# Sync-engine loads of source indices and edge attributes moved one loop body ahead, with padded DRAM arrays

A Trainium2 kernel in raw Bass, reviewed for correctness before it was run.

## The reference

~~~python
import numpy as np
import jax
import jax.numpy as jnp
def _softmax(x, axis=-1):
    return jax.nn.softmax(x, axis=axis)
def _gelu(x):
    return jax.nn.gelu(x, approximate=True)
def _silu(x):
    return jax.nn.silu(x)
def _sigmoid(x):
    return jax.nn.sigmoid(x)
def _layernorm(x, axis=-1, eps=1e-05):
    m = jnp.mean(x, axis=axis, keepdims=True)
    v = jnp.var(x, axis=axis, keepdims=True)
    return (x - m) / jnp.sqrt(v + eps)
def _scatter_add(tgt, idx, src, axis=0):
    return tgt.at[idx].add(src)
def _segment_sum(src, seg, n):
    return jax.ops.segment_sum(src, seg, n)
kernel_name = 'mk_gnn_resnorm_d1_gnn_r32_a475a3'
def setup_inputs(seed: int=0):
    np.random.seed(seed)
    _w = jnp.asarray
    def _rec_inputs():
        import jax
        import jax.numpy as jnp
        _gk = jax.random.key(seed)
        x = -0.000202 + 1 * jax.random.normal(jax.random.fold_in(_gk, 1), (3125, 128), jnp.float32)
        _s = jax.random.randint(jax.random.fold_in(_gk, 2), (25000,), 0, 3125, jnp.int32)
        _d = jax.random.randint(jax.random.fold_in(_gk, 3), (25000,), 0, 3125, jnp.int32)
        _loop = jnp.arange(3125, dtype=jnp.int32)
        src = jnp.concatenate([_s, _d, _loop])
        dst = jnp.concatenate([_d, _s, _loop])
        _o = jnp.argsort(dst, stable=True)
        src = src[_o]
        dst = dst[_o]
        edge_attr_64 = 0.000189758 + 1.00013 * jax.random.normal(jax.random.fold_in(_gk, 11), (53125, 64), jnp.float32)
        return (x, src, dst, edge_attr_64)
    x, src, dst, edge_attr_64 = _rec_inputs()
    def _L0_gnn_setup():
        import jax, jax.numpy as jnp
        import numpy as np
        N_NODES = 50000
        N_EDGES = 25000
        IN_CH = 128
        HID = 128
        EDGE_DIM = 64
        N_LAYERS = 3
        BN_EPS = 1e-05
        LN_EPS = 1e-05
        def _layer_norm(x, g, b):
            mu = jnp.mean(x, axis=-1, keepdims=True)
            var = jnp.mean(jnp.square(x - mu), axis=-1, keepdims=True)
            return (x - mu) * jax.lax.rsqrt(var + LN_EPS) * g + b
        key = jax.random.key(seed)
        ks = jax.random.split(key, 16)
        s = 1.0 / np.sqrt(HID)
        inp = {'feature_vector': jax.random.normal(ks[0], (N_NODES, IN_CH), jnp.float32), 'adj_index': jax.random.randint(ks[1], (2, N_EDGES), 0, N_NODES, jnp.int64) if jax.config.jax_enable_x64 else jax.random.randint(ks[1], (2, N_EDGES), 0, N_NODES, jnp.int32), 'edge_vector': jax.random.normal(ks[2], (N_EDGES, EDGE_DIM), jnp.float32), 'eps': jnp.zeros((N_LAYERS,), jnp.float32), 'edge_W': jax.random.normal(ks[3], (N_LAYERS, EDGE_DIM, IN_CH), jnp.float32) * (1.0 / np.sqrt(EDGE_DIM)), 'edge_b': jnp.zeros((N_LAYERS, IN_CH), jnp.float32), 'W1': jax.random.normal(ks[4], (N_LAYERS, IN_CH, HID), jnp.float32) * s, 'b1': jnp.zeros((N_LAYERS, HID), jnp.float32), 'bn_g': jnp.ones((N_LAYERS, HID), jnp.float32), 'bn_b': jnp.zeros((N_LAYERS, HID), jnp.float32), 'bn_mean': jnp.zeros((N_LAYERS, HID), jnp.float32), 'bn_var': jnp.ones((N_LAYERS, HID), jnp.float32), 'W2': jax.random.normal(ks[5], (N_LAYERS, HID, HID), jnp.float32) * s, 'b2': jnp.zeros((N_LAYERS, HID), jnp.float32), 'ln_g': jnp.ones((HID,), jnp.float32), 'ln_b': jnp.zeros((HID,), jnp.float32)}
        return inp
    _L0_gnn_all = _L0_gnn_setup()
    _L0_gnn_in = {k: v for k, v in _L0_gnn_all.items() if k in ('eps', 'edge_W', 'edge_b', 'W1', 'b1', 'bn_g', 'bn_b', 'bn_mean', 'bn_var', 'W2', 'b2', 'ln_g', 'ln_b')}
    del _L0_gnn_all
    return {'x': x, 'src': src, 'dst': dst, 'edge_attr_64': edge_attr_64, 'L0_gnn_eps': _L0_gnn_in['eps'], 'L0_gnn_edge_W': _L0_gnn_in['edge_W'], 'L0_gnn_edge_b': _L0_gnn_in['edge_b'], 'L0_gnn_W1': _L0_gnn_in['W1'], 'L0_gnn_b1': _L0_gnn_in['b1'], 'L0_gnn_bn_g': _L0_gnn_in['bn_g'], 'L0_gnn_bn_b': _L0_gnn_in['bn_b'], 'L0_gnn_bn_mean': _L0_gnn_in['bn_mean'], 'L0_gnn_bn_var': _L0_gnn_in['bn_var'], 'L0_gnn_W2': _L0_gnn_in['W2'], 'L0_gnn_b2': _L0_gnn_in['b2'], 'L0_gnn_ln_g': _L0_gnn_in['ln_g'], 'L0_gnn_ln_b': _L0_gnn_in['ln_b']}
def reference(x, src, dst, edge_attr_64, L0_gnn_eps, L0_gnn_edge_W, L0_gnn_edge_b, L0_gnn_W1, L0_gnn_b1, L0_gnn_bn_g, L0_gnn_bn_b, L0_gnn_bn_mean, L0_gnn_bn_var, L0_gnn_W2, L0_gnn_b2, L0_gnn_ln_g, L0_gnn_ln_b):
    import jax
    import jax.numpy as jnp
    def _L0_gnn_ref(feature_vector, adj_index, edge_vector, eps, edge_W, edge_b, W1, b1, bn_g, bn_b, bn_mean, bn_var, W2, b2, ln_g, ln_b):
        import jax, jax.numpy as jnp
        import numpy as np
        N_NODES = 50000
        N_EDGES = 25000
        IN_CH = 128
        HID = 128
        EDGE_DIM = 64
        N_LAYERS = 3
        BN_EPS = 1e-05
        LN_EPS = 1e-05
        def _layer_norm(x, g, b):
            mu = jnp.mean(x, axis=-1, keepdims=True)
            var = jnp.mean(jnp.square(x - mu), axis=-1, keepdims=True)
            return (x - mu) * jax.lax.rsqrt(var + LN_EPS) * g + b
        src, dst = (adj_index[0], adj_index[1])
        n = feature_vector.shape[0]
        x = feature_vector
        for k in range(N_LAYERS):
            e = edge_vector @ edge_W[k] + edge_b[k]
            msg = jax.nn.relu(x[src] + e)
            agg = jax.ops.segment_sum(msg, dst, num_segments=n)
            z = (1.0 + eps[k]) * x + agg
            h = z @ W1[k] + b1[k]
            h = (h - bn_mean[k]) * jax.lax.rsqrt(bn_var[k] + BN_EPS) * bn_g[k] + bn_b[k]
            h = jax.nn.relu(h)
            x = h @ W2[k] + b2[k]
            x = jax.nn.relu(_layer_norm(x, ln_g, ln_b))
        return x
    edge_index = jnp.stack([src, dst])
    x = _layernorm(x + _L0_gnn_ref(x, edge_index, edge_attr_64, L0_gnn_eps, L0_gnn_edge_W, L0_gnn_edge_b, L0_gnn_W1, L0_gnn_b1, L0_gnn_bn_g, L0_gnn_bn_b, L0_gnn_bn_mean, L0_gnn_bn_var, L0_gnn_W2, L0_gnn_b2, L0_gnn_ln_g, L0_gnn_ln_b), axis=-1)
    return x
_drawn_inputs = setup_inputs
def setup_inputs(seed=0):
    import zlib
    import numpy as np
    out = dict(_drawn_inputs(seed))
    spreads = {'L0_gnn_eps': (0.0, 2.0),
     'L0_gnn_edge_b': (0.0, 0.1),
     'L0_gnn_b1': (0.0, 0.8),
     'L0_gnn_bn_g': (1.0, 0.2),
     'L0_gnn_bn_b': (0.0, 2.0),
     'L0_gnn_bn_mean': (0.0, 0.8),
     'L0_gnn_bn_var': (1.0, 0.2),
     'L0_gnn_b2': (0.0, 0.8),
     'L0_gnn_ln_g': (1.0, 0.2),
     'L0_gnn_ln_b': (0.0, 0.1)}
    factors = {}
    for name, (base, spread) in spreads.items():
        noise = np.random.default_rng([zlib.crc32(name.encode()), seed]).standard_normal(out[name].shape)
        drawn = base * np.exp(spread * noise) if base else spread * noise
        out[name] = jnp.asarray(drawn.astype(out[name].dtype))
    for name, factor in factors.items():
        out[name] = (out[name] * factor).astype(out[name].dtype)
    return out
~~~

## The kernel before

This version passed the check below.

Parts that the change does not touch are left out, as marked.

~~~python
import concourse.bass as bass
from concourse import mybir
from contextlib import ExitStack
NODES, FEAT, EDGE_FEAT, LAYERS, EDGES = 3125, 128, 64, 3, 53125
EPS = 1e-5
P = 128
BANK_COLS = 512
QUAD = 4
SLOTS = 8
MIXED = SLOTS - 1
BLOCK_QUADS = 4
BLOCK_TILES = QUAD * BLOCK_QUADS
BLOCKS_IN_BODY = SLOTS // BLOCK_QUADS
BODY_TILES = QUAD * SLOTS
BODIES = -(-EDGES // (P * BODY_TILES))
EDGE_TILES = BODIES * BODY_TILES
EDGES_PAD = EDGE_TILES * P
QUADS = EDGE_TILES // QUAD
BLOCKS = EDGE_TILES // BLOCK_TILES
NODE_TILE = -(-NODES // BLOCKS)
NODE_TILES = BLOCKS
NODES_PAD = NODE_TILES * NODE_TILE
WINDOW = 64
OVERLAP = BANK_COLS - NODE_TILE
GROUP = BANK_COLS // FEAT
GROUPS = -(-NODE_TILES // GROUP)
GROUP_COLS = GROUP * NODE_TILE
X_PARTS = 3
B2_PARTS = 3
TENSOR_TILES = 2
MIXED_POOL = QUAD - TENSOR_TILES
HOTS = 3 if TENSOR_TILES == 3 else 2
PLACES = {3: [("tile", 0), ("tile", 1), ("tile", 2), ("quad", MIXED)],
          2: [("tile", 0), None, ("tile", 1), ("quad", MIXED)]}[TENSOR_TILES]
USES = [u for u in (("quad", 0), ("quad", 1), ("quad", 2), PLACES[0], ("quad", 3), PLACES[1],
                    ("quad", 4), PLACES[2], ("quad", 5), PLACES[3], ("quad", 6)) if u]
NUSES = len(USES)
E_BANKS = 4
ORDER = [0, 1, 2, 3, 4, 5, 7, 6]
FIRST_ROWS = 2 * TENSOR_TILES * P
VECS = 6
def use(l, i, kind, n):
    return (l * BODIES + i) * NUSES + (USES.index((kind, n)) + 1)
def turn(l, i, k):
    return (l * BODIES + i) * SLOTS + (ORDER.index(k) + 1)
def node(l, t):
    return l * NODE_TILES + t + 1
def build(nc, x, attr, src, src_rows_in, dst, dst_first, edge_w, vecs, w1, w2, b2, ln_g, ln_b, tables, out):
    f32, i32, bf16 = mybir.dt.float32, mybir.dt.int32, mybir.dt.bfloat16
    ALU, ACT, AX = mybir.AluOpType, mybir.ActivationFunctionType, mybir.AxisListType
    NT = NODE_TILE
    with ExitStack() as ctx:
        def sb(name, shape, dt=f32):
            return ctx.enter_context(nc.sbuf_tensor(name, shape, dt))
        def sem(name):
            return ctx.enter_context(nc.semaphore(name))
# ... lines 57 to 71 left out
        hT_all = x_rest[:, :, :].rearrange("p t d -> p (t d)")[:, 0:NODES_PAD]
        we = sb("we", [EDGE_FEAT + 1, LAYERS, FEAT])
        w1_all = sb("w1_all", [P, LAYERS, FEAT])
        w1_cur = sb("w1_cur", [P, FEAT])
# ... lines 76 to 91 left out
        ident = sb("ident", [P, P])
        attr_t = sb("attr_t", [EDGE_FEAT + 1, BLOCKS_IN_BODY, BLOCK_TILES * P])
        src_t = sb("src_t", [P, BLOCKS_IN_BODY, BLOCK_TILES], i32)
        rows = sb("rows", [P, SLOTS, QUAD, FEAT])
        pre = sb("pre", [P, 4, QUAD * FEAT])
        msg = sb("msg", [P, 4, QUAD * FEAT])
        onehot = sb("onehot", [P, 4, QUAD, WINDOW])
        src_rows = sb("src_rows", [P, (BODIES + 1) * TENSOR_TILES * P], i32)
        src_hot = sb("src_hot", [NT, HOTS, NODE_TILES, P], bf16)
        node_i = sb("node_i", [P, NODE_TILES], i32)
# ... lines 102 to 109 left out
        dst_rel = sb("dst_rel", [P, EDGE_TILES])
        base_i = sb("base_i", [P, QUADS], i32)
        col_f = sb("col_f", [P, QUADS])
        col_i = sb("col_i", [P, QUADS], i32)
        ends = sb("ends", [P, 4])
        misfits = sb("misfits", [P, 4])
# ... lines 116 to 118 left out
        ps = ctx.enter_context(nc.psum_tensor("ps", [P, 8 * BANK_COLS], f32))
        def bank(b, n=BANK_COLS):
            return ps[:, b * BANK_COLS:b * BANK_COLS + n]
        def e_bank(kind, n):
            return bank(USES.index((kind, n)) % E_BANKS)
        def z_bank(h):
            return bank(E_BANKS + h)
        def zh_cols(h, second):
            return bank(6)[:, second * 256 + h * P:second * 256 + h * P + NT]
        def y_cols(h):
            return ps[0:NT, 7 * BANK_COLS + h * FEAT:7 * BANK_COLS + (h + 1) * FEAT]
        def buffer(k):
            return 3 if k == MIXED else k % 3
        x_loaded = sem("x_loaded")
        edges_loaded = sem("edges_loaded")
        rows_loaded = sem("rows_loaded")
        more_rows_loaded = sem("more_rows_loaded")
        weights_loaded = sem("weights_loaded")
        attr_loaded = [sem(f"attr_loaded{n}") for n in range(BLOCKS_IN_BODY)]
        src_loaded = [sem(f"src_loaded{n}") for n in range(BLOCKS_IN_BODY)]
        ident_zero = sem("ident_zero")
        iota_made = sem("iota_made")
        misfit_ready = sem("misfit_ready")
        misfit_sum = sem("misfit_sum")
        flag_ready = sem("flag_ready")
        eps_ready = sem("eps_ready")
        bn_std_ready = sem("bn_std_ready")
        tables_ready = sem("tables_ready")
        gathered = [sem(f"gathered{n}") for n in range(SLOTS)]
        bank_filled = sem("bank_filled")
        bank_taken = sem("bank_taken")
        hot_ready = sem("hot_ready")
        part_ready = [sem(f"part_ready{n}") for n in range(X_PARTS)]
        rest_ready = sem("rest_ready")
        msg_ready = sem("msg_ready")
        onehot_ready = sem("onehot_ready")
        segment_done = sem("segment_done")
        flushed = sem("flushed")
        w1_ready = sem("w1_ready")
        x_eps_ready = sem("x_eps_ready")
        xT_ready = sem("xT_ready")
        z_ready = sem("z_ready")
        h_ready = sem("h_ready")
        hT_ready = sem("hT_ready")
        y_ready = sem("y_ready")
        stats_ready = sem("stats_ready")
        var_ready = sem("var_ready")
        std_ready = sem("std_ready")
        rstd_ready = sem("rstd_ready")
        norm_ready = sem("norm_ready")
        x_ready = sem("x_ready")
        table_ready = sem("table_ready")
        dve_step = sem("dve_step")
        last_var = sem("last_var")
        last_std = sem("last_std")
        out_ready = sem("out_ready")
        out_stored = sem("out_stored")
        g_filled = sem("g_filled")
        g_taken = sem("g_taken")
        g_msg = sem("g_msg")
        g_hot = sem("g_hot")
        g_used = sem("g_used")
        g_layer = sem("g_layer")
        g_step = sem("g_step")
        waits_passed = {name: sem(f"waits_passed_{name}") for name in ("pool", "act", "dve", "pe")}
        block = ctx.enter_context(nc.Block())
        def wait_alone(eng, name, semaphore, value):
            eng.wait_ge(semaphore, value)
            eng.sem_inc(waits_passed[name], 1)
        def one(array, l):
            return array[:, bass.ds(l, 1), :].rearrange("p a d -> p (a d)")
        def groups():
            return [slice(g * GROUP, min((g + 1) * GROUP, NODE_TILES)) for g in range(GROUPS)]
        @block.sync
        def _(sp):
            sp.dma_start(dst_i[:, :], dst).then_inc(edges_loaded, 16)
            sp.dma_start(first_i[:, :], dst_first).then_inc(edges_loaded, 16)
            sp.dma_start(src_rows[:, 0:FIRST_ROWS], src_rows_in[:, 0:FIRST_ROWS]).then_inc(rows_loaded, 16)
            def load_src(i, n):
                sp.dma_start(src_t[:, n, :], src[bass.ds((i * BLOCKS_IN_BODY + n) * P, P), :]).then_inc(src_loaded[n], 16)
            def load_attr(i, n):
                sp.dma_start(attr_t[0:EDGE_FEAT, n, :],
                             attr[bass.ds((i * BLOCKS_IN_BODY + n) * EDGE_FEAT, EDGE_FEAT), :]).then_inc(attr_loaded[n], 16)
            sp.wait_ge(flag_ready, 1)
            general = sp.value_load(flag[0:1, 0:1])
            with sp.If(general == 0):
                with sp.Fori(0, LAYERS) as l:
                    with sp.Fori(0, BODIES) as i:
                        for n in range(BLOCKS_IN_BODY):
                            sp.wait_ge(bank_taken, use(l, i, "quad", min((n + 1) * BLOCK_QUADS, MIXED) - 1))
                            load_src(i, n)
                            sp.wait_ge(bank_filled, use(l, i, "quad", min((n + 1) * BLOCK_QUADS, MIXED) - 1))
                            load_attr(i, n)
            with sp.Else():
                with sp.Fori(0, LAYERS) as l:
                    with sp.Fori(0, BODIES) as i:
                        for n in range(BLOCKS_IN_BODY):
                            q = l * QUADS + i * SLOTS + (n + 1) * BLOCK_QUADS
                            sp.wait_ge(g_taken, q)
                            load_src(i, n)
                            load_attr(i, n)
            for g, ts in enumerate(groups()):
                sp.wait_ge(out_ready, g + 1)
                sp.dma_start(out[ts.start * NT:ts.stop * NT, :].rearrange("(t p) d -> p t d", p=NT),
                             result[:, ts, :]).then_inc(out_stored, 16)
            sp.wait_ge(out_stored, 16 * GROUPS)
        @block.gpsimd
        def _(pool):
            def gather(source, k, tiles=QUAD):
                for j in range(tiles):
                    c = (k % BLOCK_QUADS) * QUAD + j
                    pool.indirect_dma_start(
                        rows[:, k, j, :], None, source,
                        bass.IndirectOffsetOnAxis(ap=src_t[:, k // BLOCK_QUADS, c:c + 1], axis=0),
                    ).then_inc(gathered[k], 16)
            nc.gpsimd.iota(base_i[:, :], pattern=[[-NT, BLOCKS], [0, BLOCK_QUADS]], base=NT,
                           channel_multiplier=0).then_inc(iota_made, 1)
            nc.gpsimd.iota(iota_i[:, :], pattern=[[1, BANK_COLS]], base=0, channel_multiplier=0).then_inc(iota_made, 1)
            nc.gpsimd.iota(node_i[:, :], pattern=[[NT, NODE_TILES]], base=0, channel_multiplier=1).then_inc(iota_made, 1)
            nc.gpsimd.memset(ident[:, :], 0.0).then_inc(ident_zero, 1)
            pool.wait_ge(ident_zero, 1)
            nc.gpsimd.affine_select(out=ident[:, :], in_=ident[:, :], compare_op=ALU.not_equal, fill=1.0,
                                    base=0, pattern=[[-1, P]], channel_multiplier=1).then_inc(iota_made, 1)
            pool.wait_ge(flag_ready, 1)
            general = pool.value_load(flag[0:1, 0:1])
            for l, source in enumerate([x] + tables):
                with pool.If(general == 0):
                    if l >= 1:
                        pool.wait_ge(table_ready, 16 * NODE_TILES * l)
                    with pool.Fori(0, BODIES) as i:
                        for k in ORDER:
                            if k % BLOCK_QUADS == 0:
                                pool.wait_ge(src_loaded[k // BLOCK_QUADS], (i + (1 + l * BODIES)) * 16)
                            wait_alone(pool, "pool", bank_taken, use(l, i, "quad", k))
                            gather(source, k, MIXED_POOL if k == MIXED else QUAD)
                with pool.Else():
                    if l >= 1:
                        pool.wait_ge(table_ready, 16 * l)
                    with pool.Fori(0, BODIES) as i:
                        for k in range(SLOTS):
                            if k % BLOCK_QUADS == 0:
                                pool.wait_ge(src_loaded[k // BLOCK_QUADS], (i + (1 + l * BODIES)) * 16)
                            wait_alone(pool, "pool", g_taken, i * SLOTS + (l * QUADS + k + 1))
                            gather(source, k)
        @block.scalar
        def _(act):
            act.dma_start(x_in[:, :, :], x[0:NODES_PAD, :].rearrange("(t p) d -> p t d", p=NT)).then_inc(x_loaded, 16)
            for to, of in ((we, edge_w), (vec, vecs), (w1_all, w1), (w2_all, w2), (b2_rows, b2)):
                act.dma_start(to[:, :, :], of).then_inc(weights_loaded, 16)
            for to, of in ((g_rows, ln_g), (b_rows, ln_b)):
                act.dma_start(to[:, :], of).then_inc(weights_loaded, 16)
            act.dma_start(src_rows[:, FIRST_ROWS:], src_rows_in[:, FIRST_ROWS:]).then_inc(more_rows_loaded, 16)
            act.wait_ge(x_loaded, 16)
            nc.scalar.activation(x_cur[:, :, :], x_in[:, :, :], ACT.Copy).then_inc(x_ready, NODE_TILES)
            act.wait_ge(weights_loaded, 16 * 7)
            act.wait_ge(eps_ready, 1)
            nc.scalar.activation(bn_std[:, :], vec[:, :, 4], ACT.Sqrt, bias=eps_col[:, :]).then_inc(bn_std_ready, 1)
            act.wait_ge(tables_ready, 1)
            general = act.value_load(flag[0:1, 0:1])
            def scaled(l, t, h, upto=None):
                nc.scalar.activation(x_eps[:, h, :], one(x_cur, t), ACT.Identity,
                                     scale=eps1[0:NT, bass.ds(l, 1)]).then_inc(x_eps_ready, 1)
            def hidden(l, t, h, upto=None):
                wait_alone(act, "act", h_ready, node(l, upto or t))
                nc.scalar.activation(hT[:, h, :], zh_cols(h, 1), ACT.Relu, scale=bn_scale[:, bass.ds(l, 1)],
                                     bias=bn_bias[:, bass.ds(l, 1)]).then_inc(hT_ready, 1)
            def deviation(l, t, h, upto=None):
                act.wait_ge(var_ready, node(l, t))
                nc.scalar.activation(std[:, h:h + 1], mean_var[:, h, 1:2], ACT.Sqrt,
                                     bias=eps_col[0:NT, :]).then_inc(std_ready, 1)
            def features(l, t, h, upto=None):
# ... lines 290 to 295 left out
            def message(l, i, k):
                act.wait_ge(bank_taken, use(l, i, "quad", k) + NUSES)
                nc.scalar.activation(msg[:, buffer(k), :], pre[:, buffer(k), :], ACT.Relu).then_inc(msg_ready, 1)
            def body(l, i, nodes):
# ... lines 300 to 316 left out
                message(l, i, 5)
                message(l, i, MIXED)
                if nodes:
                    deviation(l, t1, 1)
# ... lines 321 to 323 left out
            with act.If(general == 0):
                with act.Fori(0, LAYERS) as l:
# ... lines 326 to 330 left out
                    body(l, 0, False)
                    with act.Fori(1, BODIES) as i:
                        body(l, i, True)
                    last = ((NODE_TILES - 2, 0), (NODE_TILES - 1, 1))
# ... lines 335 to 337 left out
            with act.Else():
                with act.Fori(0, LAYERS) as l:
                    wait_alone(act, "act", x_ready, (l + 1) * NODE_TILES)
                    nc.scalar.activation(result, x_cur[:, :, :], ACT.Identity,
                                         scale=eps1[0:NT, bass.ds(l, 1)]).then_inc(x_eps_ready, 1)
                    with act.Fori(0, BODIES) as i:
                        for k in range(SLOTS):
                            act.wait_ge(g_taken, l * QUADS + i * SLOTS + (SLOTS + k + 1))
                            nc.scalar.activation(msg[:, k % 2, :], pre[:, k % 2, :], ACT.Relu).then_inc(g_msg, 1)
                    step = l * 6
# ... lines 348 to 373 left out
        def _(dve):
# ... lines 375 to 379 left out
            nc.vector.memset(eps_col[:, :], EPS).then_inc(eps_ready, 1)
            nc.vector.memset(attr_t[EDGE_FEAT:EDGE_FEAT + 1, :, :], 1.0)
            nc.vector.memset(ones[:, :], 1.0)
            nc.vector.memset(zeros_b[:, :], 0.0)
            nc.vector.memset(b2_split[:, :, :], 0.0)
            step(nc.vector.memset(ones_b[:, :], 1.0))
            for semaphore, value in ((bank_filled, NUSES), (bank_taken, NUSES), (flushed, 2),
                                     (g_filled, SLOTS), (g_taken, SLOTS), (g_used, 1)):
                dve.sem_inc(semaphore, value)
            dve.wait_ge(edges_loaded, 32)
# ... lines 390 to 392 left out
            nc.vector.tensor_tensor(dst_rel[:, :], dst_f[:, :], first_f[:, :], ALU.subtract)
            step(nc.vector.tensor_tensor(col_f[:, :], first_f[:, 0:EDGE_TILES:QUAD], base_i[:, :], ALU.add))
            nc.vector.tensor_reduce(ends[:, 0:1], dst_rel[:, :], AX.X, ALU.max)
            nc.vector.tensor_reduce(ends[:, 1:2], dst_rel[:, :], AX.X, ALU.min)
            nc.vector.tensor_reduce(ends[:, 2:3], col_f[:, :], AX.X, ALU.max)
            step(nc.vector.tensor_reduce(ends[:, 3:4], col_f[:, :], AX.X, ALU.min))
            nc.vector.tensor_scalar(misfits[:, 0:1], ends[:, 0:1], float(WINDOW), None, ALU.is_ge)
            nc.vector.tensor_scalar(misfits[:, 1:2], ends[:, 1:2], 0.0, None, ALU.is_lt)
# ... lines 401 to 416 left out
            for n in range(B2_PARTS):
                left = b2_rows if n == 0 else b2_rest
                step(nc.vector.tensor_copy(b2_part[:, :, :], left[:, :, :]))
                step(nc.vector.scalar_tensor_tensor(b2_split[:, :, :], b2_part[:, :, :], ident[0:B2_PARTS, n:n + 1],
# ... lines 421 to 430 left out
            def add_rows(l, i, k):
                dve.wait_ge(bank_filled, use(l, i, "quad", k) + NUSES)
                n = MIXED_POOL if k == MIXED else QUAD
                dve.wait_ge(gathered[k], (i + 1 + l * BODIES) * (16 * n))
                nc.vector.tensor_tensor(pre[:, buffer(k), 0:n * FEAT], e_bank("quad", k)[:, 0:n * FEAT],
                                        rows[:, k, 0:n, :].rearrange("p j d -> p (j d)"),
                                        ALU.add).then_inc(bank_taken, 1)
            def add_parts(l, i, j):
                dve.wait_ge(bank_filled, use(l, i, "tile", j) + NUSES)
                c = (MIXED_POOL + j) * FEAT
                nc.vector.tensor_reduce(pre[:, 3, c:c + FEAT],
                                        e_bank("tile", j)[:, 0:X_PARTS * FEAT].rearrange("p (n d) -> p d n", n=X_PARTS),
                                        AX.X, ALU.add).then_inc(bank_taken, 1)
            def windows(l, i, k):
                nc.vector.tensor_tensor(
                    onehot[:, buffer(k), :, :],
                    iota_f[:, 0:WINDOW].unsqueeze(1).to_broadcast([P, QUAD, WINDOW]),
                    dst_rel[:, bass.ds(i * BODY_TILES + k * QUAD, QUAD)].unsqueeze(2).to_broadcast([P, QUAD, WINDOW]),
                    ALU.is_equal).then_inc(onehot_ready, 1)
            def flush(l, s, h, first=False):
                dve.wait_ge(flushed, l * BLOCKS + (s + 2))
                dve.wait_ge(segment_done, l * BLOCKS + (s + 1))
                if first:
                    nc.vector.tensor_copy(z_sum[:, 0:BANK_COLS], z_bank(h)).then_inc(flushed, 1)
                    return
                nc.vector.tensor_tensor(z_sum[:, bass.ds(s * NT, OVERLAP)], z_sum[:, bass.ds(s * NT, OVERLAP)],
                                        z_bank(h)[:, 0:OVERLAP], ALU.add)
                nc.vector.tensor_copy(z_sum[:, bass.ds(s * NT + OVERLAP, NT)], z_bank(h)[:, OVERLAP:]).then_inc(flushed, 1)
            def node_sum(l, t, h, upto=None):
                dve.wait_ge(flushed, l * BLOCKS + ((BLOCKS if upto else t + 2) + 2))
                dve.wait_ge(xT_ready, node(l, upto or t))
                nc.vector.tensor_tensor(zT[:, h, :], zh_cols(h, 0), z_sum[:, bass.ds((t + 1) * NT, NT)],
# ... lines 463 to 477 left out
            def body(l, i, nodes):
                t0, t1 = i * 2 - 2, i * 2 - 1
                def quad(k):
                    add_rows(l, i, k)
                    windows(l, i, k)
                def place(n):
                    if PLACES[n] == ("quad", MIXED):
                        quad(MIXED)
                    elif PLACES[n]:
                        j = PLACES[n][1]
                        hot(i * TENSOR_TILES + (j + 1), (j + 1) % TENSOR_TILES)
                        add_parts(l, i, j)
                if nodes:
                    flush(l, i * 2 - 1, 1)
                quad(0)
                if nodes:
                    node_sum(l, t0, 0)
                quad(1)
                quad(2)
                place(0)
                if nodes:
                    node_stats(l, t0, 0)
                quad(3)
                place(1)
                quad(4)
                if nodes:
                    node_norm(l, t0, 0)
# ... lines 505 to 507 left out
                place(2)
                quad(5)
                place(3)
                if nodes:
                    node_stats(l, t1, 1)
                quad(6)
                if nodes:
                    node_norm(l, t1, 1)
            with dve.If(general == 0):
                dve.wait_ge(rows_loaded, 16)
                hot(0, 0)
                with dve.Fori(0, LAYERS) as l:
# ... lines 520 to 526 left out
                    dve.wait_ge(more_rows_loaded, 16)
                    with dve.Fori(1, BODIES) as i:
                        body(l, i, True)
                    flush(l, BLOCKS - 1, 1)
                    last = ((NODE_TILES - 2, 0), (NODE_TILES - 1, 1))
                    for stage in (node_sum, node_stats, node_norm):
                        for t, h in last:
                            stage(l, t, h, NODE_TILES - 1)
            with dve.Else():
                with dve.Fori(0, LAYERS) as l:
                    with dve.Fori(0, BODIES) as i:
                        for k in range(SLOTS):
                            q = l * QUADS + i * SLOTS + k
                            dve.wait_ge(g_filled, q + (SLOTS + 1))
                            dve.wait_ge(gathered[k], (i + 1 + l * BODIES) * (16 * QUAD))
                            nc.vector.tensor_tensor(pre[:, k % 2, :], bank(7), rows[:, k, :, :].rearrange("p j d -> p (j d)"),
                                                    ALU.add).then_inc(g_taken, 1)
                            for j in range(QUAD):
                                for g in range(GROUPS):
                                    dve.wait_ge(g_used, (q * QUAD + j) * GROUPS + (g + 1))
                                    nc.vector.tensor_scalar(
                                        onehot_all[:, :], iota_f[:, 0:GROUP_COLS], float(g * GROUP_COLS),
                                        dst_f[:, bass.ds(i * BODY_TILES + (k * QUAD + j), 1)],
                                        ALU.add, ALU.is_equal).then_inc(g_hot, 1)
                    at = l * 6
# ... lines 552 to 598 left out
        def _(pe):
# ... lines 600 to 603 left out
            def edge_term(l, k, j, cols):
                c = ((k % BLOCK_QUADS) * QUAD + j) * P
                return nc.tensor.matmul(cols, attr_t[:, k // BLOCK_QUADS, c:c + P], one(we, l),
                                        start=True, stop=True, skip_group_check=True)
            def wait_bank(l, i, kind, n):
                at = USES.index((kind, n))
                if at >= E_BANKS:
                    pe.wait_ge(bank_taken, use(l, i, *USES[at - E_BANKS]) + NUSES)
                else:
                    last = max(u for u in range(NUSES) if u % E_BANKS == at)
                    pe.wait_ge(bank_taken, use(l, i, *USES[last]))
            def edge_terms(l, i, k):
                if k == 0:
                    pe.wait_ge(attr_loaded[0], (i + 1 + l * BODIES) * 16)
                wait_bank(l, i, "quad", k)
                for j in range(MIXED_POOL if k == MIXED else QUAD):
                    ins = edge_term(l, k, j, e_bank("quad", k)[:, j * FEAT:(j + 1) * FEAT])
                ins.then_inc(bank_filled, 1)
            def gather_tile(l, i, j):
                if j == 0:
                    pe.wait_ge(attr_loaded[1], (i + 1 + l * BODIES) * 16)
                    pe.wait_ge(part_ready[2], l + 1)
                wait_bank(l, i, "tile", j)
                to = e_bank("tile", j)
                edge_term(l, MIXED, MIXED_POOL + j, to[:, 0:FEAT])
                pe.wait_ge(hot_ready, (i + l * BODIES) * TENSOR_TILES + (j + 1))
                for t in range(NODE_TILES):
                    ins = nc.tensor.matmul(to[:, 0:X_PARTS * FEAT], src_hot[:, j % HOTS, t, :],
                                           x_parts[:, t, :, :].rearrange("p n d -> p (n d)"),
                                           start=False, stop=t == NODE_TILES - 1, skip_group_check=True)
                ins.then_inc(bank_filled, 1)
            def clear(l, i, h):
                pe.wait_ge(flushed, (l * BODIES + i) * 2 + (h + 1))
                nc.tensor.matmul(z_bank(h), ones_b[0:1, :], zeros_b[:, :], start=True, stop=False, skip_group_check=True)
            def scatter(l, i, k, cols):
                pe.wait_ge(onehot_ready, turn(l, i, k))
                pe.wait_ge(msg_ready, turn(l, i, k))
                h = k // BLOCK_QUADS
                for j in range(QUAD):
                    ins = nc.tensor.matmul(ps[:, bass.ds(cols[k] + (E_BANKS + h) * BANK_COLS, WINDOW)],
                                           msg[:, buffer(k), j * FEAT:(j + 1) * FEAT], onehot[:, buffer(k), j, :],
                                           start=False, stop=False, skip_group_check=True)
                if k in (BLOCK_QUADS - 1, ORDER[-1]):
                    ins.then_inc(segment_done, 1)
            def transposed(l, t, h, upto=None):
# ... lines 649 to 661 left out
            def body(l, i, nodes):
                t0, t1 = i * 2 - 2, i * 2 - 1
                _, cols = nc.values_load_multi_w_load_instructions(
                    col_i[0:1, bass.ds(i * SLOTS, SLOTS)], engines=[mybir.EngineType.PE],
                    min_val=0, max_val=BANK_COLS - WINDOW)
                def place(n):
                    if PLACES[n] == ("quad", MIXED):
                        edge_terms(l, i, MIXED)
                    elif PLACES[n]:
                        gather_tile(l, i, PLACES[n][1])
# ... lines 672 to 700 left out
                    output(l, t1, 1)
                edge_terms(l, i, 6)
                scatter(l, i, 7, cols)
                scatter(l, i, 6, cols)
            with pe.If(general == 0):
                with pe.Fori(0, LAYERS) as l:
                    body(l, 0, False)
                    with pe.Fori(1, BODIES) as i:
                        body(l, i, True)
                    last = ((NODE_TILES - 2, 0), (NODE_TILES - 1, 1))
                    for stage in (transposed, hidden, output):
                        for t, h in last:
                            stage(l, t, h, NODE_TILES - 1)
            with pe.Else():
                with pe.Fori(0, LAYERS) as l:
                    pe.wait_ge(x_eps_ready, l + 1)
                    for g, ts in enumerate(groups()):
                        for t in range(ts.start, ts.stop):
                            c = g * BANK_COLS + (t - ts.start) * NT
                            nc.tensor.matmul(ps[:, c:c + NT], result[:, t, :], ident[0:NT, 0:NT],
                                             start=t == ts.start, stop=False, skip_group_check=True)
                    with pe.Fori(0, BODIES) as i:
                        for k in range(SLOTS):
                            q = l * QUADS + i * SLOTS + k
                            if k % BLOCK_QUADS == 0:
                                pe.wait_ge(attr_loaded[k // BLOCK_QUADS], (i + 1 + l * BODIES) * 16)
                            pe.wait_ge(g_taken, q + SLOTS)
                            for j in range(QUAD):
                                ins = edge_term(l, k, j, bank(7)[:, j * FEAT:(j + 1) * FEAT])
                            ins.then_inc(g_filled, 1)
                            pe.wait_ge(g_msg, q + 1)
                            for j in range(QUAD):
                                for g in range(GROUPS):
                                    pe.wait_ge(g_hot, (q * QUAD + j) * GROUPS + (g + 1))
                                    nc.tensor.matmul(bank(g, GROUP_COLS), msg[:, k % 2, j * FEAT:(j + 1) * FEAT],
                                                     onehot_all[:, :], start=False, stop=False,
                                                     skip_group_check=True).then_inc(g_used, 1)
                    pe.wait_ge(g_used, (l + 1) * (EDGE_TILES * GROUPS) + 1)
                    pe.sem_inc(g_layer, 1)
                    at = l * 6
                    pe.wait_ge(w1_ready, l + 1)
                    pe.wait_ge(g_step, at + 1)
                    for g, ts in enumerate(groups()):
                        n = (ts.stop - ts.start) * NT
                        ins = nc.tensor.matmul(bank(g, n), w1_cur[:, :], zT_all[:, g * GROUP_COLS:g * GROUP_COLS + n],
                                               start=True, stop=True, skip_group_check=True)
                    ins.then_inc(g_step, 1)
                    wait_alone(pe, "pe", g_step, at + 3)
                    for g, ts in enumerate(groups()):
                        n = ts.stop - ts.start
                        nc.tensor.matmul(ps[0:NT, g * BANK_COLS:g * BANK_COLS + n * FEAT], ones_b[:, 0:NT],
                                         b2_split[:, bass.ds(l, 1), :].to_broadcast([B2_PARTS, n, FEAT]),
                                         start=True, stop=False, skip_group_check=True)
                        for t in range(ts.start, ts.stop):
                            c = g * BANK_COLS + (t - ts.start) * FEAT
                            ins = nc.tensor.matmul(ps[0:NT, c:c + FEAT], hT_all[:, t * NT:(t + 1) * NT], one(w2_all, l),
                                                   start=False, stop=t == ts.stop - 1, skip_group_check=True)
                    ins.then_inc(g_step, 1)
def kernel(**inputs):
    import numpy as np
    import concourse.bacc as bacc
    from concourse.bass_utils import run_bass_kernel_spmd
    def pad(a, n, value=0):
        a = np.asarray(a)
        filled = np.full((n,) + a.shape[1:], value, a.dtype)
        filled[:a.shape[0]] = a
        return filled
    def rows(name, n):
        a = np.asarray(inputs[name])
        return np.ascontiguousarray(np.broadcast_to(a[None], (n,) + a.shape))
    dst = pad(inputs["dst"], EDGES_PAD, NODES).reshape(EDGE_TILES, P)
    src = pad(inputs["src"], EDGES_PAD)
    tensor_src = src.reshape(BODIES, SLOTS, QUAD * P)[:, MIXED, MIXED_POOL * P:]
    attr = pad(inputs["edge_attr_64"], EDGES_PAD)
    eps = np.broadcast_to(np.asarray(inputs["L0_gnn_eps"])[:, None], (LAYERS, FEAT))
    columns = [inputs["L0_gnn_" + k] for k in ("b1", "bn_g", "bn_b", "bn_mean", "bn_var")] + [eps]
    arrays = {
        "x": pad(inputs["x"], NODES_PAD),
        "attr": attr.reshape(BLOCKS, BLOCK_TILES * P, EDGE_FEAT).transpose(0, 2, 1).reshape(BLOCKS * EDGE_FEAT, -1),
        "src": src.reshape(BLOCKS, BLOCK_TILES, P).transpose(0, 2, 1).reshape(BLOCKS * P, BLOCK_TILES),
        "src_rows": np.broadcast_to(np.concatenate([tensor_src, tensor_src[:1]]).reshape(1, -1),
                                    (P, (BODIES + 1) * TENSOR_TILES * P)),
        "dst": dst.T,
        "dst_first": np.broadcast_to(np.repeat(dst[::QUAD, 0], QUAD), (P, EDGE_TILES)),
        "edge_w": np.concatenate([np.asarray(inputs["L0_gnn_edge_W"]),
                                  np.asarray(inputs["L0_gnn_edge_b"])[:, None]], 1).transpose(1, 0, 2),
        "vecs": np.stack([np.asarray(c) for c in columns], -1).transpose(1, 0, 2),
        "w1": np.asarray(inputs["L0_gnn_W1"]).transpose(1, 0, 2),
        "w2": np.asarray(inputs["L0_gnn_W2"]).transpose(1, 0, 2),
        "b2": rows("L0_gnn_b2", B2_PARTS),
        "ln_g": rows("L0_gnn_ln_g", P),
        "ln_b": rows("L0_gnn_ln_b", P),
    }
    arrays = {k + "_dram": np.ascontiguousarray(v) for k, v in arrays.items()}
    nc = bacc.Bacc("TRN2", target_bir_lowering=False, num_devices=1)
    args = [nc.dram_tensor(k, v.shape, mybir.dt.from_np(v.dtype), kind="ExternalInput").ap() for k, v in arrays.items()]
    tables = [nc.dram_tensor(f"table{n}_dram", (NODES_PAD, FEAT), mybir.dt.float32, kind="Internal").ap()
              for n in range(LAYERS - 1)]
    out = nc.dram_tensor("out_dram", (NODES_PAD, FEAT), mybir.dt.float32, kind="ExternalOutput").ap()
    build(nc, *args, tables, out)
    result = run_bass_kernel_spmd(nc, [arrays], core_ids=[0])
    return result.results[0]["out_dram"][:NODES]
~~~

## The change

The index and edge-attribute loads of the first body are issued at the start of the kernel, before the flag that picks the fast or general path is known. Inside each body the sync engine then loads the blocks of the following body. It does so once the gathers have consumed the current indices and the tensor engine has consumed the current attributes. The host repeats the first two blocks after the last, so the load after a layer's last body fetches the next layer's first body without a special case.

~~~diff
--- before.py
+++ after.py
@@ -198,26 +198,32 @@
                 sp.dma_start(src_t[:, n, :], src[bass.ds((i * BLOCKS_IN_BODY + n) * P, P), :]).then_inc(src_loaded[n], 16)
             def load_attr(i, n):
                 sp.dma_start(attr_t[0:EDGE_FEAT, n, :],
                              attr[bass.ds((i * BLOCKS_IN_BODY + n) * EDGE_FEAT, EDGE_FEAT), :]).then_inc(attr_loaded[n], 16)
+            for n in range(BLOCKS_IN_BODY):
+                load_src(0, n)
+                load_attr(0, n)
             sp.wait_ge(flag_ready, 1)
             general = sp.value_load(flag[0:1, 0:1])
             with sp.If(general == 0):
                 with sp.Fori(0, LAYERS) as l:
                     with sp.Fori(0, BODIES) as i:
                         for n in range(BLOCKS_IN_BODY):
-                            sp.wait_ge(bank_taken, use(l, i, "quad", min((n + 1) * BLOCK_QUADS, MIXED) - 1))
-                            load_src(i, n)
-                            sp.wait_ge(bank_filled, use(l, i, "quad", min((n + 1) * BLOCK_QUADS, MIXED) - 1))
-                            load_attr(i, n)
+                            for k in range(n * BLOCK_QUADS, (n + 1) * BLOCK_QUADS):
+                                tiles = MIXED_POOL if k == MIXED else QUAD
+                                sp.wait_ge(gathered[k], (i + 1 + l * BODIES) * (16 * tiles))
+                            load_src(i + 1, n)
+                            sp.wait_ge(bank_filled, use(l, i, "quad", min((n + 1) * BLOCK_QUADS, MIXED) - 1) + NUSES)
+                            load_attr(i + 1, n)
             with sp.Else():
                 with sp.Fori(0, LAYERS) as l:
                     with sp.Fori(0, BODIES) as i:
                         for n in range(BLOCKS_IN_BODY):
-                            q = l * QUADS + i * SLOTS + (n + 1) * BLOCK_QUADS
-                            sp.wait_ge(g_taken, q)
-                            load_src(i, n)
-                            load_attr(i, n)
+                            for k in range(n * BLOCK_QUADS, (n + 1) * BLOCK_QUADS):
+                                sp.wait_ge(gathered[k], (i + 1 + l * BODIES) * (16 * QUAD))
+                            load_src(i + 1, n)
+                            sp.wait_ge(g_taken, l * QUADS + i * SLOTS + (SLOTS + (n + 1) * BLOCK_QUADS))
+                            load_attr(i + 1, n)
             for g, ts in enumerate(groups()):
                 sp.wait_ge(out_ready, g + 1)
                 sp.dma_start(out[ts.start * NT:ts.stop * NT, :].rearrange("(t p) d -> p t d", p=NT),
                              result[:, ts, :]).then_inc(out_stored, 16)
@@ -767,18 +773,20 @@
         return filled
     def rows(name, n):
         a = np.asarray(inputs[name])
         return np.ascontiguousarray(np.broadcast_to(a[None], (n,) + a.shape))
+    def twice(blocks):
+        return np.concatenate([blocks, blocks[:BLOCKS_IN_BODY]])
     dst = pad(inputs["dst"], EDGES_PAD, NODES).reshape(EDGE_TILES, P)
     src = pad(inputs["src"], EDGES_PAD)
     tensor_src = src.reshape(BODIES, SLOTS, QUAD * P)[:, MIXED, MIXED_POOL * P:]
     attr = pad(inputs["edge_attr_64"], EDGES_PAD)
     eps = np.broadcast_to(np.asarray(inputs["L0_gnn_eps"])[:, None], (LAYERS, FEAT))
     columns = [inputs["L0_gnn_" + k] for k in ("b1", "bn_g", "bn_b", "bn_mean", "bn_var")] + [eps]
     arrays = {
         "x": pad(inputs["x"], NODES_PAD),
-        "attr": attr.reshape(BLOCKS, BLOCK_TILES * P, EDGE_FEAT).transpose(0, 2, 1).reshape(BLOCKS * EDGE_FEAT, -1),
-        "src": src.reshape(BLOCKS, BLOCK_TILES, P).transpose(0, 2, 1).reshape(BLOCKS * P, BLOCK_TILES),
+        "attr": twice(attr.reshape(BLOCKS, BLOCK_TILES * P, EDGE_FEAT).transpose(0, 2, 1)).reshape(-1, BLOCK_TILES * P),
+        "src": twice(src.reshape(BLOCKS, BLOCK_TILES, P).transpose(0, 2, 1)).reshape(-1, BLOCK_TILES),
         "src_rows": np.broadcast_to(np.concatenate([tensor_src, tensor_src[:1]]).reshape(1, -1),
                                     (P, (BODIES + 1) * TENSOR_TILES * P)),
         "dst": dst.T,
         "dst_first": np.broadcast_to(np.repeat(dst[::QUAD, 0], QUAD), (P, EDGE_TILES)),
~~~

## The check

The check is the build for the chip, then a run in the instruction-level simulator with its race detector on. The run must end, and the outputs must be finite and agree with the reference within bounds. The ways it can end:

A. it passes
B. a data race: two accesses to the same memory (SBUF, PSUM or DRAM) that nothing orders, a PSUM bank conflict among them
C. a semaphore race: a wait that different increments can meet, or an increment or clear that is not ordered with a wait and can change what the wait sees
D. deadlock or hang: instructions wait on each other for ever, whether the build finds the cycle, the simulator stops, or the run times out
E. NaN or inf turns up in an output or on the way
F. wrong values: finite, but they differ from the reference by more than the check allows
G. a read of memory that was never written or still holds another tile's data, or an access out of bounds
H. the build refuses the kernel: no space, an operand or instruction that the hardware rules do not allow, or a check of the builder such as low-precision accumulation
I. the chip stops the program with an error

## The review, before the run

With these constants BODIES is 13, BLOCKS is 26, NUSES is 10 and NODE_TILE is 121. The fast order of USES is q0, q1, q2, t0, q3, q4, t1, q5, q7, q6.

**src_t reuse.** The writer is `load_src(i + 1, n)`; the readers are the indirect gathers. The sync engine waits for `gathered[k]` at `(i + 1 + l * BODIES) * (16 * tiles)` for all four k of the block. The pool issues four gathers per slot and two for slot 7, and `tiles` gives 64 and 32 per body accordingly. The wait therefore needs every gather of that slot, and completion implies that its offsets were read. The next body's gathers in a block need `src_loaded`, which comes only after these waits, so later increments cannot satisfy them early.

**attr_t reuse.** The readers are `edge_term` matmuls, including those in `gather_tile`, which read block 1. For block 0 the wait is on q3, which is base + 5 + 10. For block 1 it is on q6, which is base + 10 + 10. DVE seeds `bank_filled` with 10, so these values mean the current body's fills. PE fills in USES order, so q3 covers quads 0 to 3, and q6 covers q4, t1, q5, q7 and also t0. Both tile terms are done before block 1 is overwritten.

**Load counts.** The prologue gives each `src_loaded[n]` and `attr_loaded[n]` 16. After trip (l, i) they stand at (13l + i + 2) * 16. Consumers at (l, i) wait for (13l + i + 1) * 16, which is exactly the load issued one trip earlier. Each new load follows a gather or a bank fill that itself followed the consumer's wait on the previous load, so two loads on one semaphore never overlap.

**Deadlock.** Tile 0 needs `attr_loaded[1]` before q3 is filled. That block arrived in the previous trip or the prologue, so waiting on q3 before loading the next block 1 closes no cycle. At a layer boundary the sync engine blocks on `gathered`. The gathers wait on `table_ready`, but the sync engine issues no table store, and body 0's blocks are already requested.

**General path.** Every slot has four gathers, so 64 is right. The `g_taken` threshold adds SLOTS for the seed, so it names the current body's quads 0–3, then 0–7. DVE takes a quad only after `g_filled`, so PE has finished reading its attributes. This path is safe too.

**Bounds and layout.** The largest source row is (13 * 2 + 1) * 128 + 128 = 3584, which equals 28 blocks of 128. The largest attribute row is 28 * 64 = 1792. `twice` concatenates along the block axis before the reshape, so block 26 is block 0 and block 27 is block 1. Trip 12 therefore loads body 0 again for the next layer. Dtypes are unchanged.

**Early loads.** The prologue DMA is no longer ordered after `nc.vector.memset(attr_t[EDGE_FEAT:EDGE_FEAT + 1, :, :], 1.0)`. The DMA writes partitions 0–63 and the memset writes partition 64, so no byte is shared. PE still sees the ones row through the startup waits. `attr_t` has 65 partitions and `src_t` holds 128 bytes per partition. Neither is a plausible home for one of the 128-partition setup arrays in the omitted lines.

**Builder limits.** The new wait expressions have the same form as DVE's waits on `gathered`. `bass.ds` already takes plain integers elsewhere, for example in `body(l, 0, False)`. A handful of extra waits on the sync engine should not strain registers.

**Numerics.** No arithmetic changes.

**Least trusted place.** The last trip of the last layer issues four loads that no instruction waits for. They write only `src_t` and `attr_t`, which have no reader left, and they follow the last gathers and edge terms. A stricter rule about unfinished DMAs at the end of the kernel would be the only objection. The following node work and output stores give them ample time.

Chances: A 90%, B 3%, C 2%, D 2%, E 0.5%, F 1%, G 0.5%, H 0.7%, I 0.3%.

Forecast: A

## The result

The version failed with a semaphore race.

~~~text
SemaphoreRace: The program ends on core 0 but no engine of the core is ordered after these semaphore increments. Wait for each on core 0 before the program ends (a plain Pool drain also waits for Pool's own DMAs):
  semaphore $105 attr_loaded0: SP (I-108) (incremented it to 640)
  semaphore $106 attr_loaded1: SP (I-133) (incremented it to 640)
  semaphore $107 src_loaded0: SP (I-94) (incremented it to 640)
  semaphore $108 src_loaded1: SP (I-123) (incremented it to 640)
~~~

## The repair

A later version passed the same check. Against the failing version:

~~~diff
--- before.py
+++ after.py
@@ -174,19 +174,19 @@
         out_ready = sem("out_ready")
         out_stored = sem("out_stored")
         g_filled = sem("g_filled")
         g_taken = sem("g_taken")
         g_msg = sem("g_msg")
         g_hot = sem("g_hot")
         g_used = sem("g_used")
         g_layer = sem("g_layer")
         g_step = sem("g_step")
-        waits_passed = {name: sem(f"waits_passed_{name}") for name in ("pool", "act", "dve", "pe")}
+        waits_passed = {name: sem(f"waits_passed_{name}") for name in ("sp", "pool", "act", "dve", "pe")}
         block = ctx.enter_context(nc.Block())
         def wait_alone(eng, name, semaphore, value):
             eng.wait_ge(semaphore, value)
             eng.sem_inc(waits_passed[name], 1)
         def one(array, l):
             return array[:, bass.ds(l, 1), :].rearrange("p a d -> p (a d)")
         def groups():
             return [slice(g * GROUP, min((g + 1) * GROUP, NODE_TILES)) for g in range(GROUPS)]
         @block.sync
@@ -204,31 +204,33 @@
                 load_attr(0, n)
             sp.wait_ge(flag_ready, 1)
             general = sp.value_load(flag[0:1, 0:1])
             with sp.If(general == 0):
                 with sp.Fori(0, LAYERS) as l:
                     with sp.Fori(0, BODIES) as i:
                         for n in range(BLOCKS_IN_BODY):
                             for k in range(n * BLOCK_QUADS, (n + 1) * BLOCK_QUADS):
                                 tiles = MIXED_POOL if k == MIXED else QUAD
-                                sp.wait_ge(gathered[k], (i + 1 + l * BODIES) * (16 * tiles))
+                                wait_alone(sp, "sp", gathered[k], (i + 1 + l * BODIES) * (16 * tiles))
                             load_src(i + 1, n)
                             sp.wait_ge(bank_filled, use(l, i, "quad", min((n + 1) * BLOCK_QUADS, MIXED) - 1) + NUSES)
                             load_attr(i + 1, n)
             with sp.Else():
                 with sp.Fori(0, LAYERS) as l:
                     with sp.Fori(0, BODIES) as i:
                         for n in range(BLOCKS_IN_BODY):
                             for k in range(n * BLOCK_QUADS, (n + 1) * BLOCK_QUADS):
-                                sp.wait_ge(gathered[k], (i + 1 + l * BODIES) * (16 * QUAD))
+                                wait_alone(sp, "sp", gathered[k], (i + 1 + l * BODIES) * (16 * QUAD))
                             load_src(i + 1, n)
                             sp.wait_ge(g_taken, l * QUADS + i * SLOTS + (SLOTS + (n + 1) * BLOCK_QUADS))
                             load_attr(i + 1, n)
+            for semaphore in src_loaded + attr_loaded:
+                sp.wait_ge(semaphore, (LAYERS * BODIES + 1) * 16)
             for g, ts in enumerate(groups()):
                 sp.wait_ge(out_ready, g + 1)
                 sp.dma_start(out[ts.start * NT:ts.stop * NT, :].rearrange("(t p) d -> p t d", p=NT),
                              result[:, ts, :]).then_inc(out_stored, 16)
             sp.wait_ge(out_stored, 16 * GROUPS)
         @block.gpsimd
         def _(pool):
             def gather(source, k, tiles=QUAD):
                 for j in range(tiles):
~~~

## Which parts matter

Each of these was run through the same check:

- only the part of the repair at lines 183 to 183 (from `waits_passed = {name: sem(f"waits_passed_{name}") for name in ("pool",`) of the failing version: failed with a semaphore race, as before
- only the part of the repair at lines 226 to 226 (from `for g, ts in enumerate(groups()):`) of the failing version: passed the check

## Why

The change turns the in-body loads into loads for the following body: `load_src(i + 1, n)` and `load_attr(i + 1, n)`. It also adds a first pair per block ahead of the flag, `load_src(0, n)` and `load_attr(0, n)`. It adds no consumer for the extra load.

BODIES is 13 and LAYERS is 3, so either branch makes 39 trips. Each of `src_loaded[0]`, `src_loaded[1]`, `attr_loaded[0]` and `attr_loaded[1]` therefore gets 1 + 39 = 40 loads of 16, which ends at 640.

The consumers' waits did not move. The pool waits for `src_loaded` at `(i + (1 + l * BODIES)) * 16`. The tensor engine waits for `attr_loaded` at `(i + 1 + l * BODIES) * 16`. The largest value either reaches, at l = 2 and i = 12, is 39 * 16 = 624.

The step from 624 to 640 on each semaphore thus has no waiter. In the last trip of the last layer the sync engine issues a load of each kind for each block, meant for a body that is never run. The sync engine itself then waits only for `out_ready` and `out_stored`, which are unrelated semaphores. The program ends with four DMA completions that no engine is ordered after.

The tool names exactly these four semaphores, each "incremented it to 640". The version before had 39 loads per semaphore, ending at 624, and the last consumer wait was also 624, so nothing was left over.

The part of the repair that matters is this one, placed before the output stores:

`for semaphore in src_loaded + attr_loaded:`
`sp.wait_ge(semaphore, (LAYERS * BODIES + 1) * 16)`

The value is 40 * 16 = 640, the true final count. It stands after the If/Else, so it serves both branches. The run of this part alone passed.

It is a cure and not just a way to quiet the check. After it, the sync engine really has the four transfers behind it before it can finish. It leaves the useless loads in place; skipping them in the last trip would remove them, but that is not run.

The other lines have nothing to do with the reported fault. Adding `"sp"` to `waits_passed` only declares a semaphore, and the run with that part alone failed as before. Replacing `sp.wait_ge(gathered[k], ...)` with `wait_alone(sp, "sp", gathered[k], ...)` keeps the same thresholds. It was not run alone, but the passing run did without it, so the check does not need it.

The evidence does not settle what those `wait_alone` lines are for. The message does not say which branch the four instructions belong to, though the count comes out the same in both.

## On a chip

The code gives no reader for the last four loads, so the output should not change; the risk is a transfer or semaphore increment still in flight when the program ends, and nothing shown demonstrates that on a chip. The Trainium skill's page "DMA: Bandwidth & Descriptors" says completion is not FIFO per issuing engine, so the later `out_stored` wait does not prove that these loads have landed. In practice they would probably be finished by then, since node work and output stores follow, but that rests on timing alone.

## The review in hindsight

The review found the cause and chose another letter. It wrote "The last trip of the last layer issues four loads that no instruction waits for", which is the fault the tool reports, and still forecast A with 2% on C.

The step that went wrong is "The following node work and output stores give them ample time." That puts elapsed time in the place of an ordering. It also treated a rule about DMAs unfinished at the end as merely a possible "stricter rule", without asking whether the race detector applies one.

The review's own formulas already held the answer. It gave the count after a trip as (13l + i + 2) * 16 and the consumer's wait as (13l + i + 1) * 16. At l = 2 and i = 12 these are 640 and 624, a gap that no later line closes.

The code also gave a hint. The sync engine ends with `sp.wait_ge(out_stored, 16 * GROUPS)`, an explicit wait for its last stores, and before the change the final load count equalled the final wait. The prefetch broke that equality.

The other load-ahead arguments, on buffer reuse, bounds and deadlock, agree with the passing run of the added waits alone, though which branch that run took is not shown.

## What to carry to other kernels

When loads are moved one trip ahead, compare the final value of each DMA semaphore with the largest value any engine waits for. A load issued for a trip that does not exist still needs an engine ordered after its completion before the program ends, even if nobody reads its data. Later work that takes a long time is not an ordering, and waiting on a different, later DMA that runs on fewer DMA engines does not stand in for it.
